# A change to a kernel

A Trainium2 kernel in Tile. Each change is traced through the code before it is run; then its result is given, and at the end why.

## The inputs

From the reference program:

~~~python
kernel_name = 'mk_adaln_attn_ffn_d1_seqx_r4_f3e687'
~~~

The reference program's inputs, by name, type and shape:

~~~text
x: float32 [4, 512, 512]
fside_BxSxS_0: float32 [4, 512, 512]
cond_512: float32 [4, 128]
L0_cond_w: float32 [512]
L0_cond_u: float32 [512]
L0_attn_Wq: float32 [512, 2048]
L0_attn_Wk: float32 [512, 2048]
L0_attn_Wv: float32 [512, 2048]
L0_attn_Wo: float32 [2048, 512]
L0_attn_betas: float32 [1, 16, 1, 128]
L0_cond2_w: float32 [512]
L0_cond2_u: float32 [512]
L0_ffn_W1: float32 [2048, 512]
L0_ffn_W2: float32 [512, 2048]
L0_ffn_W3: float32 [2048, 512]
~~~

## The kernel

This version passes the check below.

~~~python
import math
from contextlib import ExitStack, nullcontext
import concourse.bass as bass
import concourse.tile as tile
from concourse import mybir
from concourse._compat import with_exitstack
F32 = mybir.dt.float32
FR = mybir.dt.float32r
AF = mybir.ActivationFunctionType
ALU = mybir.AluOpType
AX = mybir.AxisListType
PSUM = bass.MemoryType.PSUM
DRAM = bass.MemoryType.DRAM
P = 128
NB, T, C = 4, 512, 512
NC = C // P
H = 16
NG = H // 2
NS = T // P
HID = 2048
DQ = 32
NH = HID // P
EXP30 = math.exp(30.0)
BIG = 3e38
EXP_LN_SET = 6
NJ = 16
NI = P // NJ
HB = 8
LATER = 150
GH = 2
STEP = 2
@with_exitstack
def tile_block(
    ctx: ExitStack,
    tc: tile.TileContext,
    xT: bass.AP,
    xB: bass.AP,
    fT: bass.AP,
    condT: bass.AP,
    cw: bass.AP,
    betas: bass.AP,
    wqk: bass.AP,
    wv: bass.AP,
    wo: bass.AP,
    w13: bass.AP,
    w2: bass.AP,
    had: bass.AP,
    eyes: bass.AP,
    mask: bass.AP,
    outT: bass.AP,
):
    nc = tc.nc
    V, S, G = nc.vector, nc.scalar, nc.gpsimd
    class Queue:
        fixed, last = False, None
        def put(self, r):
            if self.fixed and self.last is not None:
                tc.add_manual_dep(
                    r.ins,
                    self.last.name,
                    mybir.DependencyInfo(mybir.DependencyClass.NoSync, mybir.DependencyReason.DATA),
                    reason="order of the products",
                )
            self.last = r.ins
            return r
        def matmul(self, *a, **k):
            return self.put(nc.tensor.matmul(*a, **k))
        def transpose(self, *a, **k):
            return self.put(nc.tensor.transpose(*a, **k))
    PE = Queue()
    scale = 1.0 / math.sqrt(P)
    def dma(out, in_):
        return nc.sync.dma_start(out=out, in_=in_)
    class later:
        def __init__(self, n):
            self.n = n
        def __enter__(self):
            self.p = tc.cur_priority
            tc.cur_priority = self.p + self.n
        def __exit__(self, *a):
            tc.cur_priority = self.p
    S.add_instruction(
        mybir.InstLoadActFuncSet(
            name=nc.get_next_instruction_name(), engine=S.engine, ins=[], outs=[], act_func_set_id=EXP_LN_SET
        )
    )
    const = ctx.enter_context(tc.tile_pool(name="const", bufs=1))
    dram = ctx.enter_context(tc.tile_pool(name="park", bufs=1, space=DRAM))
    park2 = dram.tile([NB, P, NC, 2, NS, P // 2], F32, name="park2")
    parka = dram.tile([NB, P, NC, T], F32, name="parka")
    parkx = dram.tile([NB, P, NC, T], F32, name="parkx")
    parky = dram.tile([NB, P, NC, T], F32, name="parky")
    parkw = dram.tile([NH, P, C // DQ, DQ], F32, name="parkw")
    parkh = dram.tile([C // DQ, P, NH, DQ], F32, name="parkh")
    parkb = dram.tile([2, H * P], F32, name="parkb")
    condt = const.tile([P, NB], F32, name="condt")
    dma(condt, condT)
    cws = const.tile([P, 4, NC], F32, name="cws")
    dma(cws, cw)
    eye = const.tile([P, 2, P], F32, name="eye")
    dma(eye, eyes)
    ident, perm = eye[:, 0, :], eye[:, 1, :]
    masks = const.tile([P, P], F32, name="masks")
    dma(masks, mask)
    mz0 = const.tile([P, P + 1], F32, name="mz0")
    V.memset(mz0[:, 0:P], 0.0)
    V.memset(mz0[:, P : P + 1], -1.0 / P)
    def sigmoid(out, in_):
        S.activation(out, in_, AF.Exp, scale=-1.0)
        V.tensor_scalar(out, out, 1.0, None, ALU.add)
        V.reciprocal(out, out)
    tf = const.tile([P, NB], F32, name="tf")
    cb = const.tile([P, NB], F32, name="cb")
    hb = const.tile([P, NB], F32, name="hb")
    dec = const.tile([P, 2, NB, NC], F32, name="dec")
    rest = const.tile([P, 2, NB, NC], F32, name="rest")
    with tc.tile_pool(name="ini", bufs=1) as ini, tc.tile_pool(
        name="inip", bufs=1, space=PSUM
    ) as inip:
        ones = ini.tile([P, P], F32, name="ones")
        V.memset(ones, 1.0)
        ps = inip.tile([P, NB], F32, name="ps_tf")
        PE.matmul(ps, ones, condt, start=True, stop=True)
        sigmoid(tf, ps)
        row = ini.tile([16, P], F32, name="row")
        dma(row, betas)
        sg = ini.tile([16, P], F32, name="sg")
        sigmoid(sg, row)
        ng = ini.tile([16, P], F32, name="ng")
        om = ini.tile([16, P], F32, name="om")
        V.tensor_scalar(ng, sg, -1.0, None, ALU.mult)
        V.tensor_scalar(om, sg, -1.0, 1.0, ALU.mult, ALU.add)
        dma(parkb[0].rearrange("(h v) -> h v", v=P), ng)
        dma(parkb[1].rearrange("(h v) -> h v", v=P), om)
        V.tensor_scalar(cb, tf, -0.2, -0.8, ALU.mult, ALU.add)
        V.tensor_scalar(hb, tf, 0.5, 0.5, ALU.mult, ALU.add)
        ew = ini.tile([P, 2, NC], F32, name="ew")
        S.activation(ew, cws[:, 0:2, :], AF.Exp)
        S.activation(ew, ew, AF.Exp, scale=-1.0)
        for i in range(2):
            for b in range(NB):
                V.tensor_scalar(dec[:, i, b, :], ew[:, i, :], hb[:, b : b + 1], None, ALU.mult)
        lo = ini.tile([P, 2, NB, NC], F32, name="lo")
        V.tensor_scalar(lo, dec, -1.0, 1.0, ALU.mult, ALU.add)
        V.scalar_tensor_tensor(rest, dec, 1.0, lo, ALU.add, ALU.mult)
    def split(hi, lo, src, eng_hi, eng_lo):
        if eng_hi is S:
            S.copy(hi, src)
        else:
            eng_hi.tensor_copy(hi, src)
        eng_lo.tensor_tensor(lo, src, hi.bitcast(F32), ALU.subtract)
    attn = ExitStack()
    apool = attn.enter_context(tc.tile_pool(name="acts", bufs=1))
    cpool = attn.enter_context(tc.tile_pool(name="cond", bufs=1))
    def wkv(pool, b, c, which, done):
        dcol = dec[:, which, b, c : c + 1]
        d_bc = dcol.to_broadcast([P, T])
        kt = pool.tile([P, T], F32, name="kt")
        dma(kt, fT[b, :, c, :])
        e = pool.tile([P, T], F32, name="e")
        S.activation(e, kt, AF.Exp)
        eu = pool.tile([P, T], F32, name="eu")
        mark = S.activation(eu, kt, AF.Exp, bias=cws[:, 2 + which, c : c + 1])
        V.tensor_scalar(e, e, EXP30, None, ALU.min)
        ev = pool.tile([P, T], F32, name="ev")
        G.tensor_tensor(ev, e, kt, ALU.mult)
        last = pool.tile([P, 2], F32, name="last")
        for n, x in enumerate((e, ev)):
            V.tensor_tensor_scan(x, d_bc, x, 0.0, ALU.mult, ALU.add)
            V.tensor_tensor(last[:, n : n + 1], x[:, T - 1 : T], dcol, ALU.mult)
            S.mul(x, x, rest[:, which, b, c : c + 1])
            V.tensor_tensor_scan(x[:, ::-1], d_bc, x[:, ::-1], last[:, n : n + 1], ALU.mult, ALU.add)
        if pool is cpool:
            V.tensor_scalar(eu, eu, EXP30, None, ALU.min)
            G.tensor_tensor(e, e, eu, ALU.add)
            G.tensor_tensor(eu, eu, kt, ALU.mult)
        else:
            V.scalar_tensor_tensor(e, eu, EXP30, e, ALU.min, ALU.add)
            V.scalar_tensor_tensor(eu, eu, EXP30, kt, ALU.min, ALU.mult)
        G.tensor_tensor(ev, ev, eu, ALU.add)
        done(ev, e, eu, kt)
        return mark.ins
    def ratio(num, den, y, b):
        S.activation(y, den, AF.Ln)
        S.activation(y, y, AF.Exp, scale=-1.0)
        G.tensor_tensor(den, den, y, ALU.mult)
        V.scalar_tensor_tensor(y, den, 2.0, y, ALU.subtract, ALU.mult)
        V.scalar_tensor_tensor(num, num, cb[:, b : b + 1], y, ALU.mult, ALU.mult)
    def cond1(pool, b, c, done):
        def fin(num, den, y, kt):
            xt = kt if pool is cpool else pool.tile([P, T], F32, name="xt")
            dma(xt, xT[b, :, c, :])
            S.activation(xt, xt, AF.Exp, scale=-1.0)
            G.tensor_scalar(xt, xt, 1.0, 1.0, ALU.add, ALU.mult)
            V.scalar_tensor_tensor(den, den, 1e-8, xt, ALU.max, ALU.mult)
            V.tensor_scalar(den, den, BIG, None, ALU.min)
            ratio(num, den, y, b)
            done(num)
        return wkv(pool, b, c, 0, fin)
    def cond2_pre(pool, b, c):
        def fin(num, den, y, kt):
            V.tensor_scalar(den, den, 1e-8, BIG, ALU.max, ALU.min)
            ratio(num, den, y, b)
            nv = num.rearrange("p (s half r) -> p s half r", s=NS, half=2)
            for half in range(2):
                dma(park2[b - b % 2 + half, :, c, b % 2], nv[:, :, half, :])
        return wkv(pool, b, c, 1, fin)
    def w2_products(pool, ps_pool, hads, q):
        raw = pool.tile([P, NH, DQ], F32, name="w2raw")
        dma(raw, w2[q])
        ps = ps_pool.tile([P, NH, DQ], F32, name="big")
        nc.tensor.matmul(ps, hads, raw, start=True, stop=True)
        a = pool.tile([P, NH, DQ], F32, name="w2out")
        S.mul(a, ps, 1.0 / math.sqrt(HID))
        dma(parkh[q], a)
    def w2_sums(q):
        a = cpool.tile([P, NH, DQ], F32, name="kt")
        dma(a, parkh[q])
        o = cpool.tile([P, NH, DQ], F32, name="ev")
        for st in range(4):
            s = 1 << st
            av = a.rearrange("p (n two s) d -> p n two (s d)", two=2, s=s)
            ov = o.rearrange("p (n two s) d -> p n two (s d)", two=2, s=s)
            G.tensor_tensor(ov[:, :, 0], av[:, :, 0], av[:, :, 1], ALU.add)
            G.tensor_tensor(ov[:, :, 1], av[:, :, 0], av[:, :, 1], ALU.subtract)
            a, o = o, a
        dma(parkw[:, :, q, :].rearrange("j p d -> p j d"), a)
    wp = attn.enter_context(tc.tile_pool(name="w", bufs=1))
    jp = attn.enter_context(tc.tile_pool(name="job", bufs=2))
    rp = attn.enter_context(tc.tile_pool(name="raw", bufs=1))
    pbig = attn.enter_context(tc.tile_pool(name="pbig", bufs=3, space=PSUM))
    psml = attn.enter_context(tc.tile_pool(name="psml", bufs=1, space=PSUM))
    def load_split(src, name, bufs):
        hi = wp.tile([P, 1024], FR, name=name + "hi", bufs=bufs)
        lo = wp.tile([P, 1024], FR, name=name + "lo", bufs=bufs)
        for i in range(4):
            cols = bass.ts(i, T // 2)
            raw = rp.tile([P, T // 2], F32, name="raw", bufs=4)
            dma(raw, src[:, cols])
            split(hi[:, cols], lo[:, cols], raw, V, G)
        return hi, lo
    def load_group(g):
        ws = {}
        def qk(i):
            w = load_split(wqk[2 * g + i].rearrange("p a c k -> p (a c k)"), "qk", 3)
            ws[f"qk{i}"] = [t.rearrange("p (a c k) -> p a c k", a=2, c=NC) for t in w]
        qk(0)
        w = load_split(wv[g].rearrange("p c k -> p (c k)"), "v", 1)
        ws["v"] = [t.rearrange("p (c k) -> p c k", c=NC) for t in w]
        qk(1)
        for i, n in enumerate(("nbe", "omb")):
            t = wp.tile([P, 2 * P], F32, name=n, bufs=2)
            dma(t, parkb[i : i + 1, 256 * g : 256 * g + 256].to_broadcast([P, 256]))
            ws[n] = t.rearrange("p (h v) -> p h v", h=2)
        return ws
    def three(ps, pairs, first=True, last=True):
        n = 3 * len(pairs)
        i = 0
        for (lh, ll), (rh, rl) in pairs:
            for l, r in ((lh, rh), (lh, rl), (ll, rh)):
                PE.matmul(ps, l, r, start=first and i == 0, stop=last and i == n - 1)
                i += 1
    def values(ws, ahi, alo, out):
        vt = jp.tile([P, NS, 2, P + 1], F32, name="vt")
        vs = jp.tile([P, NS, 2, P], F32, name="vs")
        out += [vt, vs]
        G.memset(vt[:, :, :, P : P + 1], -1.0)
        whi, wlo = ws["v"]
        for tp in range(NS // 2):
            ps = pbig.tile([P, 2, 2, P], F32, name="big")
            for i in range(2):
                tsl = bass.ts(2 * tp + i, P)
                for c in range(NC):
                    three(
                        ps[:, i].rearrange("p h v -> p (h v)"),
                        [((ahi[:, c, tsl], alo[:, c, tsl]), (whi[:, c, :], wlo[:, c, :]))],
                        first=c == 0,
                        last=c == NC - 1,
                    )
                    if (i, c) in ((0, 2), (1, 1)):
                        yield
            S.copy(vt[:, 2 * tp : 2 * tp + 2, :, 0:P], ps)
            G.tensor_tensor(
                vs[:, 2 * tp : 2 * tp + 2],
                vt[:, 2 * tp : 2 * tp + 2, :, 0:P],
                ws["omb"][:, None, :, :].to_broadcast([P, 2, 2, P]),
                ALU.mult,
            )
            yield
    def project(ws, i, which, ahi, alo, out):
        whi, wlo = ws[f"qk{i}"]
        ps = pbig.tile([P, T], F32, name="big")
        for c in range(NC):
            for n, (l, r) in enumerate(((whi, ahi), (whi, alo), (wlo, ahi))):
                k = 3 * c + n
                PE.matmul(ps, l[:, which, c, :], r[:, c, :], start=k == 0, stop=k == 3 * NC - 1)
                if k in (3, 7):
                    yield
        full = jp.tile([P, T], F32, name="qk"[which] + "T")
        S.copy(full, ps)
        part = slice(P, T) if which == 0 else slice(0, T - P)
        sg = jp.tile([P, T - P], F32, name="qk"[which] + "s", bufs=3)
        S.activation(sg, full[:, part], AF.Exp)
        V.tensor_scalar(sg, sg, 1.0, None, ALU.min)
        V.scalar_tensor_tensor(sg, full[:, part], 1.0, sg, ALU.add, ALU.max)
        out += [full, sg.rearrange("p (s t) -> p s t", t=P)]
        yield
    def attend(ws, i, vt, vs, kT, ks, qT, qs, ohi, olo):
        yield
        sc = psml.tile([P, NS, P], F32, name="sc")
        for s in range(NS):
            PE.matmul(sc[:, s, :], qT[:, bass.ts(s, P)], kT[:, bass.ts(s, P)], start=True, stop=True)
        pr = jp.tile([P, NS, P], F32, name="pr")
        V.tensor_tensor(pr, sc, masks[:, None, :].to_broadcast([P, NS, P]), ALU.add)
        mx = jp.tile([P, NS], F32, name="mx")
        V.reduce_max(mx, pr, axis=AX.X)
        V.tensor_scalar(mx, mx, -scale, None, ALU.mult)
        sm = jp.tile([P, NS], F32, name="sm")
        for s in range(NS):
            S.activation(
                pr[:, s, :], pr[:, s, :], AF.Exp, bias=mx[:, s : s + 1], scale=scale, accum_out=sm[:, s : s + 1]
            )
        V.reciprocal(sm, sm)
        V.tensor_tensor(pr, pr, sm[:, :, None].to_broadcast([P, NS, P]), ALU.mult)
        kn_ps = psml.tile([P, NS - 1, P], F32, name="tr")
        for s in range(NS - 1):
            PE.transpose(kn_ps[:, s, :], ks[:, s, :], ident)
        kn = jp.tile([P, NS - 1, P], F32, name="kn")
        S.copy(kn, kn_ps)
        yield
        mem = mz0
        ams = []
        for s in range(NS):
            if s > 0:
                n = 2 if s < NS - 1 else 1
                qk_ps = psml.tile([P, 2, P + 1], F32, name="qk")
                if n == 2:
                    PE.matmul(qk_ps[:, 1, :], ks[:, s, :], mem, start=True, stop=True)
                PE.matmul(qk_ps[:, 0, :], qs[:, s - 1, :], mem, start=True, stop=True)
                rd = jp.tile([P, 2], F32, name="rd")
                V.reciprocal(rd[:, 0:n], qk_ps[:, 0:n, P])
                if n == 2:
                    V.scalar_tensor_tensor(
                        vt[:, s, i, 0:P], qk_ps[:, 1, 0:P], rd[:, 1:2], vt[:, s, i, 0:P], ALU.mult, ALU.add
                    )
                am = jp.tile([P, P], F32, name="am", bufs=6)
                V.scalar_tensor_tensor(am, qk_ps[:, 0, 0:P], rd[:, 0:1], ws["nbe"][:, i, :], ALU.mult, ALU.mult)
                ams.append(am)
                yield
            if s < NS - 1:
                up = psml.tile([P, P + 1], F32, name="up")
                PE.matmul(up, kn[:, s, :], vt[:, s, i, :], start=True, stop=True)
                new = jp.tile([P, P + 1], F32, name="mem", bufs=3)
                V.tensor_tensor(new, up, mem, ALU.add)
                mem = new
                yield
            if s == 1:
                pt_ps = psml.tile([P, NS, P], F32, name="tr")
                for t in range(NS):
                    PE.matmul(pt_ps[:, t, :], pr[:, t, :], perm, is_transpose=True, start=True, stop=True)
                pt = jp.tile([P, NS, P], F32, name="pt", bufs=1)
                S.copy(pt, pt_ps)
        yield "out"
        at = psml.tile([P, NS, P], F32, name="at")
        for s in range(NS):
            PE.matmul(at[:, s, :], vs[:, s, i, :], pt[:, s, :], start=True, stop=s == 0)
            if s > 0:
                PE.matmul(at[:, s, :], ams[s - 1], perm, is_transpose=True, start=False, stop=True)
        av = at.rearrange("p s (j i) -> p j s i", j=NJ)
        S.copy(ohi, av)
        V.tensor_tensor(olo, av, ohi.bitcast(F32), ALU.subtract)
    def project_out(k, ohi, olo, lo=0, n=T):
        cols = slice(lo, lo + n)
        for c in range(NC):
            ps = pbig.tile([P, n], F32, name="big")
            for jq in range(4):
                raw = op.tile([P, 4, P], F32, name="wor", bufs=3)
                dma(raw, wo[c, jq])
                whi = op.tile([P, 4, P], FR, name="wohi", bufs=2)
                wlo = op.tile([P, 4, P], FR, name="wolo", bufs=2)
                split(whi, wlo, raw, V, V)
                for i in range(4):
                    j = 4 * jq + i
                    three(
                        ps,
                        [((whi[:, i, :], wlo[:, i, :]), (ohi[:, j, cols], olo[:, j, cols]))],
                        first=j == 0,
                        last=j == NJ - 1,
                    )
                    if n == T or i % 2:
                        yield
            for m in range(lo, lo + n, T // 2):
                part = slice(m, m + T // 2)
                xc = rp.tile([P, T // 2], F32, name="raw", bufs=4)
                dma(xc, xB[k, :, c, part])
                V.tensor_tensor(xc, xc, ps[:, m - lo : m - lo + T // 2], ALU.add)
                dma(parkx[k, :, c, part], xc)
                sg = rp.tile([P, T // 2], F32, name="raw", bufs=4)
                S.activation(sg, xc, AF.Exp, scale=-1.0)
                S.activation(sg, sg, AF.Ln, bias=1.0)
                gate = S.activation(sg, sg, AF.Exp, scale=-1.0)
                b2 = rp.tile([P, T // 2], F32, name="raw", bufs=4)
                dma(b2, park2[k, :, c].rearrange("p b s r -> p (b s r)")[:, part])
                V.tensor_tensor(b2, b2, sg, ALU.mult)
                sent = dma(parky[k, :, c, part], b2)
        return gate.ins, sent.ins
    def act_tiles():
        return (
            apool.tile([P, NC, T], FR, name="hi", bufs=2),
            apool.tile([P, NC, T], FR, name="lo", bufs=2),
        )
    acts = {}
    ws = load_group(0)
    with tc.tile_pool(name="start1", bufs=1) as s1, tc.tile_pool(name="start0", bufs=3) as s0, tc.tile_pool(
        name="startw", bufs=4
    ) as sw:
        for b in range(2):
            hi, lo = acts[b] = act_tiles()
            for c in range(NC):
                pool = (cpool, s1)[c % 2] if b else s0
                with tc.issue_after(mark) if b else nullcontext():
                    m = cond1(pool, b, c, lambda a: split(hi[:, c, :], lo[:, c, :], a, S, V))
                mark = mark if b else m
        with later(LATER):
            hads = sw.tile([P, P], F32, name="hads", bufs=1)
            dma(hads, had)
            for q in range(C // DQ):
                w2_products(sw, pbig, hads, q)
    op = attn.enter_context(tc.tile_pool(name="wo", bufs=1, reuse_waits="tile"))
    opool = attn.enter_context(tc.tile_pool(name="heads", bufs=1, reuse_waits="tile"))
    conds = [lambda b=b, c=c: cond2_pre(cpool, b, c) for b in range(2) for c in range(NC)]
    conds += [
        lambda b=b, c=c: cond1(cpool, b, c, lambda a: dma(parka[b, :, c, :], a)) for b in range(2, NB) for c in range(NC)
    ]
    conds += [lambda b=b, c=c: cond2_pre(cpool, b, c) for b in range(2, NB) for c in range(NC)]
    pend = []
    for q in range(C // DQ):
        pend += conds[:1] + [lambda q=q: w2_sums(q)] + conds[1:2]
        conds = conds[2:]
    chains = []
    def advance(stop=None):
        for ch in list(chains):
            ch["wait"] -= 1
            if ch["wait"] > 0 or (ch["part"][0] == stop and ch["at"] == "out"):
                continue
            try:
                ch["at"] = next(ch["gen"])
                ch["wait"] = STEP
            except StopIteration:
                chains.remove(ch)
    def run(gen, stop=None):
        for _ in gen:
            advance(stop)
    def flat(t):
        return t.rearrange("p j b s h i -> p j (b s h i)")
    waiting = None
    PE.fixed = True
    for pair in range(2):
        for half in range(2):
            k = 2 * pair + half
            ohi = opool.tile([P, NJ, 2, NS, HB, NI], FR, name="ohi")
            olo = opool.tile([P, NJ, 2, NS, HB, NI], FR, name="olo")
            for gg in range(HB // 2):
                g = half * HB // 2 + gg
                for n in range(2):
                    ahi, alo = acts[2 * pair + n]
                    if n == 1 and (pair, g) != (1, NG - 1):
                        nxt = load_group((g + 1) % NG)
                    v = []
                    run(values(ws, ahi, alo, v))
                    for i in range(2):
                        qk = []
                        run(project(ws, i, 1, ahi, alo, qk))
                        run(project(ws, i, 0, ahi, alo, qk))
                        o = (slice(None), slice(None), n, slice(None), 2 * gg + i, slice(None))
                        chains.append(dict(gen=attend(ws, i, *v, *qk, ohi[o], olo[o]), wait=STEP, at=None, part=(k, n)))
                        if pend:
                            with later(LATER):
                                pend.pop(0)()
                    if waiting:
                        while any(ch["part"][0] < k for ch in chains):
                            advance(k)
                        run(project_out(*waiting), k)
                        waiting = None
                    if pair == 0 and g == NG - 1:
                        hi, lo = acts[2 + n] = act_tiles()
                        for c in range(NC):
                            for cols in (slice(0, T // 2), slice(T // 2, T)):
                                a = rp.tile([P, T // 2], F32, name="raw", bufs=4)
                                dma(a, parka[2 + n, :, c, cols])
                                split(hi[:, c, cols], lo[:, c, cols], a, V, G)
                ws = nxt
            waiting = (k, flat(ohi), flat(olo))
    while any(ch["part"] == (3, 0) for ch in chains):
        advance()
    run(project_out(*waiting, 0, T // 2))
    while chains:
        advance()
    before = tc.cur_priority
    rest_of = project_out(*waiting, T // 2, T // 2)
    while True:
        try:
            next(rest_of)
        except StopIteration as e:
            gate, sent = e.value
            break
    PE.fixed = False
    attn.close()
    fp = ctx.enter_context(tc.tile_pool(name="ffn", bufs=2, reuse_waits="tile"))
    wf = ctx.enter_context(tc.tile_pool(name="wf", bufs=1, reuse_waits="tile"))
    xf = {
        n: ctx.enter_context(tc.tile_pool(name=n, bufs=1, reuse_waits="tile"))
        for n in ("a0", "a1", "y0", "a2", "a3", "y1", "y2", "y3")
    }
    po = ctx.enter_context(tc.tile_pool(name="po", bufs=4, space=PSUM, reuse_waits="tile"))
    pg = ctx.enter_context(tc.tile_pool(name="pg", bufs=2, space=PSUM, reuse_waits="tile"))
    pl = ctx.enter_context(tc.tile_pool(name="pl", bufs=2, space=PSUM, reuse_waits="tile"))
    x1, acts = {}, {}
    def block(b):
        hi = xf[f"a{b}"].tile([P, NC, T], FR, name="hi")
        lo = xf[f"a{b}"].tile([P, NC, T], FR, name="lo")
        x1[b] = xf[f"y{b}"].tile([P, NC, T], F32, name="y")
        for c in range(NC):
            b2 = fp.tile([P, T], F32, name="b2")
            dma(b2, parky[b, :, c, :])
            split(hi[:, c, :], lo[:, c, :], b2, V, G)
        acts[b] = (hi, lo)
    def ffn_weights(hc):
        raw = wf.tile([P, 2, NC, P], F32, name="raw13", bufs=2)
        dma(raw, w13[hc])
        h13 = wf.tile([P, 2, NC, P], FR, name="w13hi", bufs=4)
        l13 = wf.tile([P, 2, NC, P], FR, name="w13lo", bufs=4)
        split(h13, l13, raw, V, G)
        raw = wf.tile([P, NC, P], F32, name="raw2", bufs=2)
        dma(raw.rearrange("p q d -> p (q d)"), parkw[hc].rearrange("p q d -> p (q d)"))
        h2 = wf.tile([P, NC, P], FR, name="w2hi", bufs=4)
        l2 = wf.tile([P, NC, P], FR, name="w2lo", bufs=4)
        split(h2, l2, raw, V, G)
        return (h13, l13), (h2, l2)
    after = tc.cur_priority
    tc.cur_priority = before
    block(0)
    nxt = [ffn_weights(hc) for hc in range(GH)]
    block(1)
    block(2)
    tc.cur_priority = max(after, tc.cur_priority)
    block(3)
    with tc.issue_after(sent):
        for b in range(NB):
            dma(x1[b], parkx[b])
    for g in range(NH // GH):
        w13s, w2s = zip(*nxt)
        if g < NH // GH - 1:
            nxt = [ffn_weights((g + 1) * GH + k) for k in range(GH)]
        for b in range(NB):
            ahi, alo = acts[b]
            hid = []
            for k in range(GH):
                whi, wlo = w13s[k]
                gp = pg.tile([P, T], F32, name="gp")
                three(gp, [((whi[:, 0, c, :], wlo[:, 0, c, :]), (ahi[:, c, :], alo[:, c, :])) for c in range(NC)])
                lp = pl.tile([P, T], F32, name="lp")
                three(lp, [((whi[:, 1, c, :], wlo[:, 1, c, :]), (ahi[:, c, :], alo[:, c, :])) for c in range(NC)])
                gs = fp.tile([P, T], F32, name="gs")
                with tc.issue_after(gate) if g == 0 else nullcontext():
                    S.activation(gs, gp, AF.Silu)
                V.tensor_tensor(gs, gs, lp, ALU.mult)
                hi = fp.tile([P, T], FR, name="hhi", bufs=4)
                lo = fp.tile([P, T], FR, name="hlo", bufs=4)
                split(hi, lo, gs, S, G)
                hid.append((hi, lo))
            for c in range(NC):
                op = po.tile([P, T], F32, name="op")
                three(op, [((w2s[k][0][:, c, :], w2s[k][1][:, c, :]), hid[k]) for k in range(GH)])
                V.tensor_tensor(x1[b][:, c, :], x1[b][:, c, :], op, ALU.add)
                if g == NH // GH - 1:
                    dma(outT[b, :, c, :], x1[b][:, c, :])
def kernel(**inputs):
    import numpy as np
    import concourse.bacc as bacc
    from concourse.bass_utils import run_bass_kernel_spmd
    a = {k: np.asarray(v) for k, v in inputs.items()}
    def chan(x):
        return x.transpose(0, 2, 1).reshape(NB, NC, P, T).transpose(0, 2, 1, 3)
    def blocked(x):
        x = x.reshape(2, 2, P, NC, NS, 2, P // 2)
        return x.transpose(0, 5, 2, 3, 1, 4, 6).reshape(NB, P, NC, T)
    def unblocked(y):
        y = y.reshape(2, 2, P, NC, 2, NS, P // 2)
        return y.transpose(0, 4, 2, 3, 5, 1, 6).reshape(NB, P, NC, T)
    def per_head(w):
        return w.reshape(NC, P, H, P).transpose(2, 1, 0, 3)
    def rows(w):
        return w.reshape(NH, P, NC, P).transpose(0, 3, 2, 1)
    hh = np.array([[1.0]], np.float32)
    for _ in range(7):
        hh = np.block([[hh, hh], [hh, -hh]])
    eye = np.eye(P, dtype=np.float32)
    tri = np.where(np.tril(np.ones((P, P), bool)), 0.0, -1e30).astype(np.float32)
    cols = [a[n].reshape(NC, P).T for n in ("L0_cond_w", "L0_cond2_w", "L0_cond_u", "L0_cond2_u")]
    arrays = {
        "xT": chan(a["x"]),
        "xB": blocked(chan(a["x"])),
        "fT": chan(a["fside_BxSxS_0"]),
        "condT": a["cond_512"].T,
        "cw": np.stack(cols, axis=1),
        "betas": a["L0_attn_betas"].reshape(H, P),
        "wqk": np.stack([per_head(a["L0_attn_Wq"]), per_head(a["L0_attn_Wk"])], axis=2),
        "wv": a["L0_attn_Wv"].reshape(NC, P, NG, 2 * P).transpose(2, 1, 0, 3),
        "wo": a["L0_attn_Wo"].reshape(4, 4, P, NC, P).transpose(3, 0, 2, 1, 4),
        "w13": np.stack([rows(a["L0_ffn_W1"]), rows(a["L0_ffn_W3"])], axis=2),
        "w2": a["L0_ffn_W2"].reshape(C // DQ, DQ, NH, P).transpose(0, 3, 2, 1),
        "had": hh,
        "eyes": np.stack([eye, eye[:, np.arange(P).reshape(NI, NJ).T.reshape(-1)]], axis=1),
        "mask": tri,
    }
    arrays = {k: np.ascontiguousarray(v) for k, v in arrays.items()}
    nc = bacc.Bacc("TRN2", target_bir_lowering=False, num_devices=1)
    args = {
        k: nc.dram_tensor(k, v.shape, mybir.dt.from_np(v.dtype), kind="ExternalInput").ap() for k, v in arrays.items()
    }
    args["outT"] = nc.dram_tensor("outT", (NB, P, NC, T), F32, kind="ExternalOutput").ap()
    with tile.TileContext(nc, schedule_with_timeline_sim=True) as tc:
        tile_block(tc, **args)
    r = run_bass_kernel_spmd(nc, [arrays], core_ids=[0])
    got = unblocked(np.asarray(r.results[0]["outT"]))
    return np.ascontiguousarray(got.transpose(0, 3, 2, 1).reshape(NB, T, C))
~~~

## The check

Each version is built for the chip and then run in the instruction-level simulator with its race detector on. The run must end, and the outputs must be finite and agree with the reference within bounds. A version can fail by a data race, a semaphore race, a deadlock, NaN or inf, wrong values, a read of memory that it has not written, or a refusal by the build. The simulator fills memory that was never written with NaN and refuses most reads of bytes that still belong to an earlier tile. Tile gives a tile its slot at its first write; tiles of one tag take their slots in the order in which the code first writes them, while other ready work may be reordered; a deadlock over slots is found when the kernel is built.

## Change 1, to the kernel above

~~~diff
--- before.py
+++ after.py
@@ -98,10 +98,8 @@
     cws = const.tile([P, 4, NC], F32, name="cws")
     dma(cws, cw)
     eye = const.tile([P, 2, P], F32, name="eye")
-    dma(eye, eyes)
     ident, perm = eye[:, 0, :], eye[:, 1, :]
     masks = const.tile([P, P], F32, name="masks")
-    dma(masks, mask)
     mz0 = const.tile([P, P + 1], F32, name="mz0")
     V.memset(mz0[:, 0:P], 0.0)
     V.memset(mz0[:, P : P + 1], -1.0 / P)
@@ -122,16 +120,6 @@
         ps = inip.tile([P, NB], F32, name="ps_tf")
         PE.matmul(ps, ones, condt, start=True, stop=True)
         sigmoid(tf, ps)
-        row = ini.tile([16, P], F32, name="row")
-        dma(row, betas)
-        sg = ini.tile([16, P], F32, name="sg")
-        sigmoid(sg, row)
-        ng = ini.tile([16, P], F32, name="ng")
-        om = ini.tile([16, P], F32, name="om")
-        V.tensor_scalar(ng, sg, -1.0, None, ALU.mult)
-        V.tensor_scalar(om, sg, -1.0, 1.0, ALU.mult, ALU.add)
-        dma(parkb[0].rearrange("(h v) -> h v", v=P), ng)
-        dma(parkb[1].rearrange("(h v) -> h v", v=P), om)
         V.tensor_scalar(cb, tf, -0.2, -0.8, ALU.mult, ALU.add)
         V.tensor_scalar(hb, tf, 0.5, 0.5, ALU.mult, ALU.add)
         ew = ini.tile([P, 2, NC], F32, name="ew")
@@ -151,7 +139,7 @@
         eng_lo.tensor_tensor(lo, src, hi.bitcast(F32), ALU.subtract)
     attn = ExitStack()
     apool = attn.enter_context(tc.tile_pool(name="acts", bufs=1))
-    cpool = attn.enter_context(tc.tile_pool(name="cond", bufs=1))
+    cpool = None
     def wkv(pool, b, c, which, done):
         dcol = dec[:, which, b, c : c + 1]
         d_bc = dcol.to_broadcast([P, T])
@@ -160,7 +148,7 @@
         e = pool.tile([P, T], F32, name="e")
         S.activation(e, kt, AF.Exp)
         eu = pool.tile([P, T], F32, name="eu")
-        mark = S.activation(eu, kt, AF.Exp, bias=cws[:, 2 + which, c : c + 1])
+        S.activation(eu, kt, AF.Exp, bias=cws[:, 2 + which, c : c + 1])
         V.tensor_scalar(e, e, EXP30, None, ALU.min)
         ev = pool.tile([P, T], F32, name="ev")
         G.tensor_tensor(ev, e, kt, ALU.mult)
@@ -171,12 +159,12 @@
             S.mul(x, x, rest[:, which, b, c : c + 1])
             V.tensor_tensor_scan(x[:, ::-1], d_bc, x[:, ::-1], last[:, n : n + 1], ALU.mult, ALU.add)
         if pool is cpool:
-            V.tensor_scalar(eu, eu, EXP30, None, ALU.min)
+            mark = V.tensor_scalar(eu, eu, EXP30, None, ALU.min)
             G.tensor_tensor(e, e, eu, ALU.add)
             G.tensor_tensor(eu, eu, kt, ALU.mult)
         else:
             V.scalar_tensor_tensor(e, eu, EXP30, e, ALU.min, ALU.add)
-            V.scalar_tensor_tensor(eu, eu, EXP30, kt, ALU.min, ALU.mult)
+            mark = V.scalar_tensor_tensor(eu, eu, EXP30, kt, ALU.min, ALU.mult)
         G.tensor_tensor(ev, ev, eu, ALU.add)
         done(ev, e, eu, kt)
         return mark.ins
@@ -228,26 +216,26 @@
     wp = attn.enter_context(tc.tile_pool(name="w", bufs=1))
     jp = attn.enter_context(tc.tile_pool(name="job", bufs=2))
     rp = attn.enter_context(tc.tile_pool(name="raw", bufs=1))
-    pbig = attn.enter_context(tc.tile_pool(name="pbig", bufs=3, space=PSUM))
-    psml = attn.enter_context(tc.tile_pool(name="psml", bufs=1, space=PSUM))
-    def load_split(src, name, bufs):
-        hi = wp.tile([P, 1024], FR, name=name + "hi", bufs=bufs)
-        lo = wp.tile([P, 1024], FR, name=name + "lo", bufs=bufs)
+    def load_split(src, name, pool, bufs, eng):
+        hi = pool.tile([P, 1024], FR, name=name + "hi", bufs=bufs)
+        lo = pool.tile([P, 1024], FR, name=name + "lo", bufs=bufs)
         for i in range(4):
             cols = bass.ts(i, T // 2)
             raw = rp.tile([P, T // 2], F32, name="raw", bufs=4)
             dma(raw, src[:, cols])
-            split(hi[:, cols], lo[:, cols], raw, V, G)
+            split(hi[:, cols], lo[:, cols], raw, eng, G)
         return hi, lo
-    def load_group(g):
+    def load_group(g, eng=V, extra=None):
         ws = {}
-        def qk(i):
-            w = load_split(wqk[2 * g + i].rearrange("p a c k -> p (a c k)"), "qk", 3)
+        def more(bufs):
+            return (extra, 1) if extra else (wp, bufs)
+        def qk(i, pool, bufs):
+            w = load_split(wqk[2 * g + i].rearrange("p a c k -> p (a c k)"), "qk", pool, bufs, eng)
             ws[f"qk{i}"] = [t.rearrange("p (a c k) -> p a c k", a=2, c=NC) for t in w]
-        qk(0)
-        w = load_split(wv[g].rearrange("p c k -> p (c k)"), "v", 1)
+        qk(0, wp, 3)
+        w = load_split(wv[g].rearrange("p c k -> p (c k)"), "v", *more(1), eng)
         ws["v"] = [t.rearrange("p (c k) -> p c k", c=NC) for t in w]
-        qk(1)
+        qk(1, *more(3))
         for i, n in enumerate(("nbe", "omb")):
             t = wp.tile([P, 2 * P], F32, name=n, bufs=2)
             dma(t, parkb[i : i + 1, 256 * g : 256 * g + 256].to_broadcast([P, 256]))
@@ -260,11 +248,58 @@
             for l, r in ((lh, rh), (lh, rl), (ll, rh)):
                 PE.matmul(ps, l, r, start=first and i == 0, stop=last and i == n - 1)
                 i += 1
-    def values(ws, ahi, alo, out):
+    def value_tiles(out):
         vt = jp.tile([P, NS, 2, P + 1], F32, name="vt")
         vs = jp.tile([P, NS, 2, P], F32, name="vs")
         out += [vt, vs]
         G.memset(vt[:, :, :, P : P + 1], -1.0)
+        return vt, vs
+    def keep_values(ws, tp, ps, vt, vs):
+        S.copy(vt[:, 2 * tp : 2 * tp + 2, :, 0:P], ps)
+        G.tensor_tensor(
+            vs[:, 2 * tp : 2 * tp + 2],
+            vt[:, 2 * tp : 2 * tp + 2, :, 0:P],
+            ws["omb"][:, None, :, :].to_broadcast([P, 2, 2, P]),
+            ALU.mult,
+        )
+    def keep_projection(which, ps, out):
+        full = jp.tile([P, T], F32, name="qk"[which] + "T")
+        S.copy(full, ps)
+        part = slice(P, T) if which == 0 else slice(0, T - P)
+        sg = jp.tile([P, T - P], F32, name="qk"[which] + "s", bufs=3)
+        S.activation(sg, full[:, part], AF.Exp)
+        V.tensor_scalar(sg, sg, 1.0, None, ALU.min)
+        V.scalar_tensor_tensor(sg, full[:, part], 1.0, sg, ALU.add, ALU.max)
+        out += [full, sg.rearrange("p (s t) -> p s t", t=P)]
+    def first_job(pool, ws, ahi, alo, v, qk):
+        vp = [pool.tile([P, 2, 2, P], F32, name=f"v{tp}") for tp in range(NS // 2)]
+        qp = [[pool.tile([P, T], F32, name=f"qk{i}{which}") for which in range(2)] for i in range(2)]
+        for c in range(NC):
+            for tp in range(NS // 2):
+                for i in range(2):
+                    tsl = bass.ts(2 * tp + i, P)
+                    three(
+                        vp[tp][:, i].rearrange("p h v -> p (h v)"),
+                        [((ahi[:, c, tsl], alo[:, c, tsl]), [w[:, c, :] for w in ws["v"]])],
+                        first=c == i == 0,
+                        last=c == NC - 1 and i == 1,
+                    )
+            for i in range(2):
+                for which in (1, 0):
+                    three(
+                        qp[i][which],
+                        [([w[:, which, c, :] for w in ws[f"qk{i}"]], (ahi[:, c, :], alo[:, c, :]))],
+                        first=c == 0,
+                        last=c == NC - 1,
+                    )
+        vt, vs = value_tiles(v)
+        for i in range(2):
+            for which in (1, 0):
+                keep_projection(which, qp[i][which], qk[i])
+        for tp in range(NS // 2):
+            keep_values(ws, tp, vp[tp], vt, vs)
+    def values(ws, ahi, alo, out):
+        vt, vs = value_tiles(out)
         whi, wlo = ws["v"]
         for tp in range(NS // 2):
             ps = pbig.tile([P, 2, 2, P], F32, name="big")
@@ -279,13 +314,7 @@
                     )
                     if (i, c) in ((0, 2), (1, 1)):
                         yield
-            S.copy(vt[:, 2 * tp : 2 * tp + 2, :, 0:P], ps)
-            G.tensor_tensor(
-                vs[:, 2 * tp : 2 * tp + 2],
-                vt[:, 2 * tp : 2 * tp + 2, :, 0:P],
-                ws["omb"][:, None, :, :].to_broadcast([P, 2, 2, P]),
-                ALU.mult,
-            )
+            keep_values(ws, tp, ps, vt, vs)
             yield
     def project(ws, i, which, ahi, alo, out):
         whi, wlo = ws[f"qk{i}"]
@@ -296,14 +325,7 @@
                 PE.matmul(ps, l[:, which, c, :], r[:, c, :], start=k == 0, stop=k == 3 * NC - 1)
                 if k in (3, 7):
                     yield
-        full = jp.tile([P, T], F32, name="qk"[which] + "T")
-        S.copy(full, ps)
-        part = slice(P, T) if which == 0 else slice(0, T - P)
-        sg = jp.tile([P, T - P], F32, name="qk"[which] + "s", bufs=3)
-        S.activation(sg, full[:, part], AF.Exp)
-        V.tensor_scalar(sg, sg, 1.0, None, ALU.min)
-        V.scalar_tensor_tensor(sg, full[:, part], 1.0, sg, ALU.add, ALU.max)
-        out += [full, sg.rearrange("p (s t) -> p s t", t=P)]
+        keep_projection(which, ps, out)
         yield
     def attend(ws, i, vt, vs, kT, ks, qT, qs, ohi, olo):
         yield
@@ -410,23 +432,47 @@
             apool.tile([P, NC, T], FR, name="lo", bufs=2),
         )
     acts = {}
-    ws = load_group(0)
-    with tc.tile_pool(name="start1", bufs=1) as s1, tc.tile_pool(name="start0", bufs=3) as s0, tc.tile_pool(
-        name="startw", bufs=4
-    ) as sw:
+    with (
+        tc.tile_pool(name="startx", bufs=1) as sx,
+        tc.tile_pool(name="start0", bufs=4) as s0,
+        tc.tile_pool(name="startw", bufs=3) as sw,
+        tc.tile_pool(name="w2p", bufs=2, space=PSUM) as w2p,
+        tc.tile_pool(name="first", bufs=1, space=PSUM) as fps,
+    ):
+        def betas_and_masks():
+            dma(eye, eyes)
+            dma(masks, mask)
+            row = sw.tile([16, P], F32, name="row", bufs=1)
+            dma(row, betas)
+            sg = sw.tile([16, P], F32, name="sg", bufs=1)
+            sigmoid(sg, row)
+            ng = sw.tile([16, P], F32, name="ng", bufs=1)
+            om = sw.tile([16, P], F32, name="om", bufs=1)
+            V.tensor_scalar(ng, sg, -1.0, None, ALU.mult)
+            V.tensor_scalar(om, sg, -1.0, 1.0, ALU.mult, ALU.add)
+            dma(parkb[0].rearrange("(h v) -> h v", v=P), ng)
+            dma(parkb[1].rearrange("(h v) -> h v", v=P), om)
         for b in range(2):
             hi, lo = acts[b] = act_tiles()
             for c in range(NC):
-                pool = (cpool, s1)[c % 2] if b else s0
                 with tc.issue_after(mark) if b else nullcontext():
-                    m = cond1(pool, b, c, lambda a: split(hi[:, c, :], lo[:, c, :], a, S, V))
+                    m = cond1(s0, b, c, lambda a: split(hi[:, c, :], lo[:, c, :], a, S, V if b else G))
                 mark = mark if b else m
-        with later(LATER):
-            hads = sw.tile([P, P], F32, name="hads", bufs=1)
-            dma(hads, had)
-            for q in range(C // DQ):
-                w2_products(sw, pbig, hads, q)
+            if b == 0:
+                betas_and_masks()
+                weights = {0: load_group(0, S)}
+                v1, qk1 = [], [[], []]
+                first_job(fps, weights[0], hi, lo, v1, qk1)
+                with later(LATER):
+                    hads = sw.tile([P, P], F32, name="hads", bufs=1)
+                    dma(hads, had)
+                    for q in range(C // DQ):
+                        w2_products(sw, w2p, hads, q)
+                weights[1] = load_group(1, S, sx)
+    pbig = attn.enter_context(tc.tile_pool(name="pbig", bufs=3, space=PSUM, reuse_waits="tile"))
+    psml = attn.enter_context(tc.tile_pool(name="psml", bufs=1, space=PSUM, reuse_waits="tile"))
     op = attn.enter_context(tc.tile_pool(name="wo", bufs=1, reuse_waits="tile"))
+    cpool = attn.enter_context(tc.tile_pool(name="cond", bufs=1))
     opool = attn.enter_context(tc.tile_pool(name="heads", bufs=1, reuse_waits="tile"))
     conds = [lambda b=b, c=c: cond2_pre(cpool, b, c) for b in range(2) for c in range(NC)]
     conds += [
@@ -435,7 +481,7 @@
     conds += [lambda b=b, c=c: cond2_pre(cpool, b, c) for b in range(2, NB) for c in range(NC)]
     pend = []
     for q in range(C // DQ):
-        pend += conds[:1] + [lambda q=q: w2_sums(q)] + conds[1:2]
+        pend += conds[:2] + [lambda q=q: w2_sums(q)]
         conds = conds[2:]
     chains = []
     def advance(stop=None):
@@ -460,36 +506,42 @@
             k = 2 * pair + half
             ohi = opool.tile([P, NJ, 2, NS, HB, NI], FR, name="ohi")
             olo = opool.tile([P, NJ, 2, NS, HB, NI], FR, name="olo")
-            for gg in range(HB // 2):
+            jobs = [(gg, n) for gg in range(HB // 2) for n in range(2)]
+            if k == 0:
+                jobs[1:3] = jobs[2:0:-1]
+            for gg, n in jobs:
                 g = half * HB // 2 + gg
-                for n in range(2):
-                    ahi, alo = acts[2 * pair + n]
-                    if n == 1 and (pair, g) != (1, NG - 1):
-                        nxt = load_group((g + 1) % NG)
-                    v = []
+                ahi, alo = acts[2 * pair + n]
+                if n == 1 and (pair, g) != (1, NG - 1) and (g + 1) % NG not in weights:
+                    weights[(g + 1) % NG] = load_group((g + 1) % NG)
+                ws = weights[g] if n == 0 else weights.pop(g)
+                ready = k == gg == n == 0
+                v = v1 if ready else []
+                if not ready:
                     run(values(ws, ahi, alo, v))
-                    for i in range(2):
-                        qk = []
+                for i in range(2):
+                    qk = qk1[i] if ready else []
+                    if not ready:
                         run(project(ws, i, 1, ahi, alo, qk))
                         run(project(ws, i, 0, ahi, alo, qk))
-                        o = (slice(None), slice(None), n, slice(None), 2 * gg + i, slice(None))
-                        chains.append(dict(gen=attend(ws, i, *v, *qk, ohi[o], olo[o]), wait=STEP, at=None, part=(k, n)))
-                        if pend:
-                            with later(LATER):
-                                pend.pop(0)()
-                    if waiting:
-                        while any(ch["part"][0] < k for ch in chains):
-                            advance(k)
-                        run(project_out(*waiting), k)
-                        waiting = None
-                    if pair == 0 and g == NG - 1:
-                        hi, lo = acts[2 + n] = act_tiles()
-                        for c in range(NC):
-                            for cols in (slice(0, T // 2), slice(T // 2, T)):
-                                a = rp.tile([P, T // 2], F32, name="raw", bufs=4)
-                                dma(a, parka[2 + n, :, c, cols])
-                                split(hi[:, c, cols], lo[:, c, cols], a, V, G)
-                ws = nxt
+                    o = (slice(None), slice(None), n, slice(None), 2 * gg + i, slice(None))
+                    gen = attend(ws, i, *v, *qk, ohi[o], olo[o])
+                    chains.append(dict(gen=gen, wait=STEP + 6 * (ready and i), at=None, part=(k, n)))
+                    if pend and (k > 0 or gg > 1 or gg == n == 1):
+                        with later(LATER):
+                            pend.pop(0)()
+                if waiting:
+                    while any(ch["part"][0] < k for ch in chains):
+                        advance(k)
+                    run(project_out(*waiting), k)
+                    waiting = None
+                if pair == 0 and g == NG - 1:
+                    hi, lo = acts[2 + n] = act_tiles()
+                    for c in range(NC):
+                        for cols in (slice(0, T // 2), slice(T // 2, T)):
+                            a = rp.tile([P, T // 2], F32, name="raw", bufs=4)
+                            dma(a, parka[2 + n, :, c, cols])
+                            split(hi[:, c, cols], lo[:, c, cols], a, V, G)
             waiting = (k, flat(ohi), flat(olo))
     while any(ch["part"] == (3, 0) for ch in chains):
         advance()
~~~

### Trace

1. Hunks in order.
 - `dma(eye, eyes)`, `dma(masks, mask)` and the betas block leave the head for `betas_and_masks`, with `row/sg/ng/om` now in `sw`.
 - `cpool` starts as `None`. `mark` in `wkv` becomes a VectorE instruction.
 - `pbig`/`psml` open later, with tile-wise waits. `load_split`/`load_group` gain a pool and an engine.
 - `value_tiles`, `keep_values` and `keep_projection` are factored out. `first_job` is new, with six PSUM tiles.
 - Start pools become `sx` (bufs 1), `s0` (4), `sw` (3), `w2p` (2 banks) and `first`. `cpool` opens after `op`.
 - `pend` is reordered and starts later. The job order for `k == 0` is swapped, `weights` is a dict, and the second first-job chain waits 6 more.

2. PSUM count. `inip` is closed before the start pools open. `w2p` holds tag `big` twice: [P,16,32] fp32 = 2048 bytes, 2 banks. `first` holds `v0`, `v1`, `qk00`, `qk01`, `qk10`, `qk11`, one bank each: 6. The total is 8. After the `with`, `pbig` has 3 and `psml` has sc, tr, qk, up, at = 5: again 8. It fits.

3. Accumulation in `first_job`. `vp[tp]` is one bank with column halves i=0 and i=1, both open across c. Does a second start wipe partial sums? `first=c == i == 0` is true only for c=0, i=0. That one start clears the bits of the bank over all four quadrants, as M is 128. At c=0, i=1 nothing starts: its columns' bits are clear, so its first product overwrites. From c=1 on, both halves add. The Trainium skill (PSUM) names this idiom, first_mm only on the first matmul in the bank with disjoint columns. `last` is set only for i=1, and on hardware last_mm has no effect.

4. Can i=1's first product go ahead of the start, as `PE.fixed` is still False? Both read the same `ahi` tile at chunk c and the same `whi`. The start needs only the hi halves; `alo` and `wlo` are computed from their hi halves, so no i=1 product is ready earlier than the start, which also comes first in the code. Nothing found. The four `qp` tiles have their own banks and start at c=0.

5. Operands. `[w[:, c, :] for w in ws["v"]]` gives (hi, lo), and `qk` likewise. `keep_projection` runs which=1, then 0, so `qk1[i]` is kT, ks, qT, qs, which is the order of `attend`. `split(..., S, G)` copies SBUF to SBUF on ScalarE and subtracts on GpSimd, with no PSUM operand. `V if b else G` is evaluated at once, since `done` is called inside `cond1`.

6. Moved writes. `betas_and_masks()` runs before `load_group(0, S)`, so `parkb` is written before the broadcast loads, and `eye`/`masks` before any `attend`. With `cpool` None, `pool is cpool` is False for `s0`, so `xt` gets its own tile and both branches set `mark`. For b=1, `issue_after(mark)` orders VectorE work after b=0, c=3, which needs nothing from b=1: no cycle.

7. SBUF. `sx`: 4 tiles of 4096 bytes = 16 KiB. `s0`: 4 × 5 × 2 KiB = 40 KiB plus the small `last` tiles. `sw`: 12 KiB plus about 2.5 KiB. That is about 71 KiB. Afterwards `op` 14 + `cpool` 8 + `opool` 64 = 86 KiB, the same three pools that made the peak before. The peak does not grow.

8. `weights` by hand. Jobs for k=0: `jobs[2:0:-1]` gives (0,0),(1,0),(0,1),(1,1),(2,0)... At (0,1), group 1 is already present, so no load, and group 0 is popped. At (1,1), group 2 is loaded and group 1 popped. At (3,1) group 4 is loaded. At k=1, (3,1), group 0 is loaded again, having been popped. At pair 1, g=7 nothing loads. Every key exists at its read.

9. Slots. In `wp`, `qkhi` has 3: group 0 takes two, group 1's first takes the third, and group 2 takes group 0's after (0,1). `v` has 1: group 2 follows group 0, also after (0,1). `nbe` has 2: group 2's load is traced at (1,1), while group 0's chains from (0,1) still have reads to come. Those reads stand earlier on TensorE than anything needing group 2's `nbe`, so the DMA only waits.

10. Chain timing. A job that runs gives 6 + 12 = 18 advances; a chain needs 10 turns, 2 advances apart. First turns: (0,0) i=0 at 2, i=1 at 8, (1,0) at 14 and 20. `vt` (2 slots) is wanted again in (0,1) from advance 19, while chain i=1 ends at 26. PE has two `big` tiles for values and a third for the first projection, whose second yield is advance 26, so the chain finishes before a fourth `big` is needed.
 - `am` (6): order A8 A12 B14 A16 B18 C20 B22; A's reads end at 20, so B22 gets a free slot. D26 follows B's end within advance 26.
 - `mem` (3): A6 A10 B12 A14 B16 C18, each slot already retired.
 - `pt` (1): B's is written at 18 while A reads at 20; `tr` is held until then and next wanted at 22. No deadlock.

11. Deferred work in time? Pops start at (1,1): five jobs in k=0 give 10. `project_out` of k=0 runs after 12 pops; conds 0..7 end at pend index 10, so 11 are needed. `parka[2]` needs 17 and `parka[3]` 23; the read at k=1, (3,0) comes after 24. All 40 are popped before the FFN reads `parkw`. All are written first.

12. `sx` is closed at the end of the `with`, yet `weights[1]` keeps `v` and the second `qk` there, read in jobs (1,0) and (1,1). Can later tiles overwrite them? `op` starts at `sx`'s base (14 KiB) and `cpool`'s first 2 KiB covers the tail. `op` is first written in `project_out` at k=1. `cpool` is first written by the pop after (1,1) i=0, traced before the i=1 projection still reading `qk1`. Each release depends on all accessors of its tile, so `kt`'s first write should wait for those matmuls, and they need nothing from `cpool`. Whether an access after the pool's close is refused outright is not shown by the printed lines; no line proves a fault.

13. `ohi`/`olo` overlie `s0` and `sw`. Their first writes wait for b=1's conditioning and the `w2_products`, which use `nc.tensor` outside the fixed queue and two `w2p` banks of their own, and wait on no chain. No cycle.

14. Weighing: bank, slot and pop counts all close, some with one to spare. The riskiest new access is the read of `weights[1]` from the closed `sx`; releases tied to every accessor, and the pop condition `gg == n == 1`, close it as far as the code shows. The forecast is a pass, with that late read as the remaining risk.

Verdict before the run: it passes the check (chance of passing: 72 in 100).

### Result

The version passed the check.

## Why change 1 passed

A near version produced NaN or inf:

~~~text
NonfiniteError: park2_61 has 32768 nan elements, 100%
~~~

From that version to this one:

~~~diff
--- before.py
+++ after.py
@@ -528,5 +528,5 @@
                     gen = attend(ws, i, *v, *qk, ohi[o], olo[o])
                     chains.append(dict(gen=gen, wait=STEP + 6 * (ready and i), at=None, part=(k, n)))
-                    if pend and (k > 0 or gg > 1 or n > gg == 1):
+                    if pend and (k > 0 or gg > 1 or gg == n == 1):
                         with later(LATER):
                             pend.pop(0)()
~~~

The tightest point is a DRAM read after a write. At k=1's first job, `run(project_out(*waiting), k)` reads `park2[0]`, and the pops from `pend` are what fill it. With `pend += conds[:2] + [lambda q=q: w2_sums(q)]`, the eighth conditioning (b=1, c=3) is at index 10, so 11 pops are needed.

In the passing version `gg == n == 1` admits job (1,1). Jobs (1,1), (2,0), (2,1), (3,0) and (3,1) give 10 pops, and k=1's first job gives 2 before `project_out`: 12.

The near version's `n > gg == 1` asks for n above gg with gg equal to 1. As n is 0 or 1 this is never true, so pops began at gg=2: 8 + 2 = 10, one short. `park2[0, :, 3, 1]` was then unwritten when `dma(b2, park2[k, :, c]...[:, part])` read it. That half is 128 × 256 = 32768 elements, matching "32768 nan elements, 100%". The name in the message fits; that it was c=3, second half, is likely, by this count. That a wait cannot help when the write is traced after the read follows from the code order; the NaN fill of unwritten memory comes from the check's rules.

On a chip. No chip run of this version is shown, and a pass in the simulator leaves that open.

The trace in hindsight. The forecast was right. Step 11 decided it: 12 pops against the 11 needed is correct, and the near version's 10 show how thin that margin is.

Step 9 is false in "Those reads stand earlier on TensorE": `nbe` is read by `V.scalar_tensor_tensor`, on VectorE, and `omb` by `G.tensor_tensor`, on GpSimd.

Step 14 is false in saying the pop condition closes the read of `weights[1]`: `gg == n == 1` lets a pop come before the i=1 projections of (1,1), as step 12 says. It protects `park2` instead.

Step 12 rested on builder behaviour for tiles of a closed pool; the pass settles that for build and simulator only.

To carry over. When a change delays or reorders deferred work that fills a DRAM buffer, count the pops made before the first read against the index of the last writer in the list, and evaluate a chained comparison for every loop value.
